# A change to a kernel

A Trainium2 kernel in raw Bass. Each change is traced through the code before it is run; then its result is given, and at the end why.

## The inputs

From the reference program:

~~~python
kernel_name = 'mk_hybrid_d1_jaxref_r4_4eb8dd'
~~~

The reference program's inputs, by name, type and shape:

~~~text
L0_attn_a_x: float32 [4, 1024, 256]
L0_attn_a_Wq: float32 [256, 256]
L0_attn_a_Wk: float32 [256, 256]
L0_attn_a_Wv: float32 [256, 256]
L0_attn_a_Wo: float32 [256, 256]
L0_attn_b_w_qkv: float32 [768, 256]
L0_attn_b_w_fc: float32 [256, 256]
L0_attn_b_b_fc: float32 [256]
L0_attn_b_gamma: float32 [256]
L0_attn_b_beta: float32 [256]
L0_ffn_norm_scale: float32 [256]
L0_ffn_gate_w: float32 [256, 8]
L0_ffn_gate_b: float32 [8]
L0_ffn_mlp1_w: float32 [8, 256, 1024]
L0_ffn_mlp1_b: float32 [8, 1024]
L0_ffn_mlp2_w: float32 [8, 512, 256]
L0_ffn_mlp2_b: float32 [8, 256]
~~~

## The kernel

This version passes the check below. Parts that the changes do not touch are left out, as marked.

~~~python
from contextlib import ExitStack
import concourse.bass as bass
from concourse import mybir
F32 = mybir.dt.float32
BF16 = mybir.dt.bfloat16
I32 = mybir.dt.int32
I16 = mybir.dt.int16
ALU = mybir.AluOpType
ACT = mybir.ActivationFunctionType
AX = mybir.AxisListType
P = 128
B, S, D = 4, 1024, 256
T = B * S
NT = T // P
# ... lines 15 to 21 left out
ROUND = 1.5 * 2 ** 23
# ... lines 23 to 29 left out
E, I = 8, 512
KI = I // P
LIMIT, ALPHA = 7.0, 1.702
MT = 2 * T // P + E - 1
SLOTS = MT * P
def paired(eng, count, body, lead=1):
# ... lines 36 to 58 left out
    def sb(self, name, shape, dt=F32):
        return self.ctx.enter_context(self.nc.sbuf_tensor(self.tag + name, shape, dt))
    def ps(self, name, shape, dt=F32):
        return self.ctx.enter_context(self.nc.psum_tensor(self.tag + name, shape, dt))
    def sem(self, name):
        s = self.ctx.enter_context(self.nc.semaphore(self.tag + name))
        if self.spent is not None:
            assert s.num not in [t.num for t in self.spent], "a spent semaphore is used again"
            self.spent.append(s)
        return s
# ... lines 69 to 79 left out
def project_qkv(nc, mem, g, x_dram, qk_dram):
# ... lines 81 to 101 left out
        mem.sem(s) for s in ("x_f", "st_f", "mv_f", "std_f", "rstd_f", "n_f", "tried"))
# ... lines 103 to 118 left out
    with nc.Block(no_gpsimd_drain=True) as block:
# ... lines 120 to 146 left out
        def _(pool):
            first_constants(pool, g)
            def pads(i):
                at = g["V"][:, 4 * i:4 * (i + 1), :, :, :].rearrange("p u k h c -> p (u k h) c")
                pool.memset(at[:, :, DK:PAD], 0.0).then_inc(pad_done, 1)
                pool.wait_ge(pad_done, i + 1)
                pool.memset(at[:, :, DK:DK + 1], 1.0)
            def step(c, s, first, last):
                for m in range(4):
                    slot = m % 2
                    pool.wait_ge(mid_done, 4 * c + m + 1)
                    pool.tensor_tensor(part[:, s, m, 2], rest[:, slot], part[:, s, m, 1],
                                       ALU.subtract).then_inc(lo_done, 1)
# ... lines 160 to 167 left out
        def _(act):
# ... lines 169 to 180 left out
            def turned(c, s):
                act.wait_ge(t_done, c + 1)
                act.copy(nT[:, s, 1, :], p_t[:, 1, :]).then_inc(nT1_done, 1)
# ... lines 184 to 191 left out
            def step(c, s, first, last):
                for m in range(4):
                    slot = m % 2
# ... lines 195 to 197 left out
                    act.copy(part[:, s, m, 0], p_qk[:, slot, :]).then_inc(hi_done, 1)
                    act.wait_ge(rest_done, 4 * c + m + 1)
                    act.copy(part[:, s, m, 1], rest[:, slot]).then_inc(mid_done, 1)
# ... lines 201 to 211 left out
        def _(dve):
            def statistics(c, s):
                for t in range(4):
                    last = dve.bn_stats(stats[:, t, :], tile_of(g["X"], c * 4 + t))
# ... lines 216 to 226 left out
                    last = dve.tensor_scalar(n[:, s, t, :], tile_of(g["X"], c * 4 + t), mv[:, s, t, 0:1],
                                             rstd[:, s, t:t + 1], ALU.subtract, ALU.mult)
                last.then_inc(n_done, 1)
            def first_maxima(c, slot):
                for k in first_items(c, slot):
                    _, hs, w, place = items[k]
                    dve.wait_ge(first_done, k + 1)
                    dve.tensor_reduce(g["mx"][:, hs[0]:hs[-1] + 1, place],
                                      p_first[:, k % 2, 0:w * len(hs)].rearrange("p (h w) -> p h w", w=w),
                                      AX.X, ALU.max).then_inc(first_read, 1)
# ... lines 237 to 253 left out
                    last = dve.tensor_scalar(n[:, 0, t, :], g["X"][:, t, :], mv[:, 0, t, 0:1],
                                             rstd[:, 0, t:t + 1], ALU.subtract, ALU.mult)
# ... lines 256 to 260 left out
            def step(c, s, first, last):
# ... lines 262 to 266 left out
                for m in range(4):
                    slot = m % 2
# ... lines 269 to 273 left out
                    dve.tensor_tensor(rest[:, slot], p_qk[:, slot, :], part[:, s, m, 0],
                                      ALU.subtract).then_inc(rest_done, 1)
# ... lines 276 to 381 left out
def attend_a(nc, mem, g, qk_dram, o_dram):
    items = sn_items()
    NI = len(items)
    AHEAD = 10
# ... lines 386 to 406 left out
    st_done, exp_done, mask_done, pv_done = (mem.sem(s) for s in ("st_d", "exp_d", "mask_d", "pv_d"))
# ... lines 408 to 411 left out
    def weights(kb, h, q0, q1):
        first = [S * (kb % 3) - P * sum(range(kb % 3)) for kb in range(4)] + [S, S + 4 * P, 2 * S - P, 2 * S + P]
        at = first[kb] - P * kb
# ... lines 415 to 417 left out
    with nc.Block(no_gpsimd_drain=True) as block:
        @block.sync
        def _(sp):
# ... lines 421 to 436 left out
            for m in range(4):
                for half in range(2):
                    sp.wait_ge(g["part_out"][half][m], 32 * (T // 1024))
# ... lines 440 to 461 left out
        def _(pool):
            later_constants(pool, g)
            def step(u, s, first, last):
                for kb in range(QB):
                    pool.wait_ge(exp_done, NS * u + ends[kb])
# ... lines 467 to 472 left out
        def _(act):
            def copy_out(u, c):
# ... lines 475 to 477 left out
                act.copy(OT[c], p_o[:, c, :]).then_inc(o_copied[c], 1)
# ... lines 479 to 482 left out
            def step(u, s):
                first = is_first(u)
                for i, (kb, h, n, a, b) in enumerate(steps):
# ... lines 486 to 488 left out
                    act.activation(weights(kb, slice(h, h + n), a, b),
                                   p_st[:, i % RING, 0:n * (b - a)].rearrange("p (n w) -> p n w", n=n),
                                   ACT.Exp, scale=DK ** -0.5).then_inc(exp_done, 1)
# ... lines 492 to 504 left out
        def _(dve):
# ... lines 506 to 508 left out
            def maxima(u, s):
                for k, (_, hs, w, place) in enumerate(items if u else []):
                    dve.wait_ge(sn_done, NI * (u - 1) + k + 1)
                    dve.tensor_reduce(mx[:, hs[0]:hs[-1] + 1, place],
                                      p_sn[:, (s + k) % RING, 0:w * len(hs)].rearrange("p (h w) -> p h w", w=w),
                                      AX.X, ALU.max).then_inc(sn_read, 1)
# ... lines 515 to 520 left out
                dve.tensor_scalar(mpart[:, 0], mx[:, :, 0:8], -1.0, None, ALU.mult).then_inc(mx_step, 1)
                dve.wait_ge(mx_step, 4 * u + 2)
                dve.scalar_tensor_tensor(out=mrest[:, :, :], in0=mx[:, :, 0:8], scalar=-1.0, in1=mpart[:, 0],
                                         op0=ALU.mult, op1=ALU.subtract).then_inc(mx_step, 1)
# ... lines 525 to 527 left out
                dve.tensor_tensor(mpart[:, 2], mrest[:, :, :], mpart[:, 1], ALU.subtract).then_inc(mp_done, 1)
# ... lines 529 to 531 left out
        def _(pe):
            def scores_by_query(u, s, k):
# ... lines 534 to 542 left out
                for h, qb, k0, kw, col in segments:
                    out = p_sn[:, (s + k) % RING, col:col + kw]
                    diagonal = k0 + kw == (qb + 1) * P
                    mm = pe.matmul(out, Qst[0:ROWS, s, h, qb * P:(qb + 1) * P], Kst[0:ROWS, s, h, k0:k0 + kw],
                                   start=True, stop=True, skip_group_check=True)
                    if diagonal:
                        mm = pe.matmul(p_sn[:, (s + k) % RING, col + kw - P:col + kw], g["identb"][:, :], g["maskb"][:, :],
                                       start=False, stop=True, skip_group_check=True)
                mm.then_inc(sn_done, 1)
            def maxima_by_row(u, s):
                pe.wait_ge(mp_done, u + 1)
                pe.transpose(turned_maxima(s), mpart[:, :, :, :].rearrange("p r h q -> p (r h q)"),
                             g["identb"][:, :]).then_inc(mr_done, 1)
            def scores_by_key(u, s, i):
                kb, h0, n, a, b = steps[i]
                if not (is_first(u) and i < RING):
                    pe.wait_ge(exp_done, NS * u + i + 1 - RING)
                for j in range(n):
                    mm = pe.matmul(p_st[:, i % RING, j * (b - a):(j + 1) * (b - a)],
                                   Kst[0:ROWS + MROWS, s, h0 + j, kb * P:(kb + 1) * P],
                                   Qst[0:ROWS + MROWS, s, h0 + j, a:b], start=True, stop=True, skip_group_check=True)
# ... lines 564 to 586 left out
            def step(u, s):
# ... lines 588 to 590 left out
                count = NI if left >= 2 else NI - AHEAD if left == 1 else 0
                for what in UNIT_ORDER:
                    if what == "s":
                        scores_by_key(u, s, i)
                        i += 1
                        if left == 1 and done == count and i == NS - 6:
                            maxima_by_row(u + 1, (s + 2) % 3)
                    elif what == "q":
                        k = AHEAD + done
                        if k < min(NI, AHEAD + count):
                            scores_by_query(u + 1, (s + 1) % 3, k)
                        elif done < count:
                            scores_by_query(u + 2, (s + 2) % 3, k - NI)
                        done = min(done + 1, count)
# ... lines 605 to 612 left out
def out_rows(nc, mem, g, o_dram, t_dram, acc):
    C = DK + 1
    DEEP, GROUP = 3, 4
# ... lines 616 to 634 left out
        mem.sem(s) for s in ("rows_d", "rec_d", "on_d", "to_d", "onT_d", "px_d", "x_d"))
    st_done, mv_done, root_done, inv_done, coef_done = (
        mem.sem(s) for s in ("st_d", "mv_d", "root_d", "inv_d", "coef_d"))
    n_done, t_done, added, tp_done, tT_done, l_done, x_out = (
        mem.sem(s) for s in ("n_d", "t_d", "added", "tp_d", "tT_d", "l_d", "x_out"))
# ... lines 640 to 646 left out
    def x_of(j):
        return g["X"][:, j, :]
    def turned_rows_of(q):
        b, at = 2 * q // QB, 2 * q % QB * P
        return o_dram[b * HG:(b + 1) * HG, :, at:at + 2 * P].rearrange("u (h c) t -> h c u t", c=PAD)
# ... lines 652 to 656 left out
    with nc.Block(no_gpsimd_drain=True) as block:
        @block.sync
        def _(sp):
# ... lines 660 to 670 left out
            def store(c):
                rows = slice(GROUP * c * P, GROUP * (c + 1) * P)
# ... lines 673 to 677 left out
                sp.dma_start(acc[rows, :].rearrange("(t p) d -> p t d", p=P),
                             g["X"][:, GROUP * c:GROUP * (c + 1), :]).then_inc(x_out, 16)
# ... lines 680 to 692 left out
            sp.dma_start(acc[T:T + P, :], g["X"][:, 0, :]).then_inc(x_out, 16)
# ... lines 694 to 697 left out
        def _(pe):
# ... lines 699 to 730 left out
            def logits(j):
# ... lines 732 to 734 left out
                for k in range(KD):
                    mm = pe.matmul(p_l[:, E * j:E * (j + 1)], tT[:, j % 2, k * P:(k + 1) * P], gw[:, k, :],
                                   start=(k == 0), stop=(k == KD - 1), skip_group_check=True)
# ... lines 738 to 750 left out
        def _(act):
            def out_turned(j):
# ... lines 753 to 755 left out
                act.copy(OnT[:, j % 2, :], p_o[:, 0:D]).then_inc(onT_done, 1)
            def deviations(c):
                at = slice(GROUP * c, GROUP * (c + 1))
                act.wait_ge(mv_done, c + 1)
                act.activation(root[:, 0, at], g["mv"][:, at, 1], ACT.Sqrt, bias=g["eps"][:, :]).then_inc(root_done, 1)
                act.activation(root[:, 1, at], g["mv"][:, at, 1], ACT.Sqrt, bias=g["eps2"][:, :], scale=1.0 + EPS
# ... lines 762 to 769 left out
            def turned(j):
# ... lines 771 to 773 left out
                act.copy(tT[:, j % 2, :], p_t[:, j % 2, 0:D]).then_inc(tT_done, 1)
# ... lines 775 to 786 left out
        def _(dve):
# ... lines 788 to 792 left out
            def attended(j):
# ... lines 794 to 797 left out
                dve.tensor_tensor(On[:, j % 2, :].rearrange("p (u h d) -> p u h d", u=HG, d=DK),
                                  rows[:, :, 0:HG * DK].rearrange("p u (h d) -> p u h d", d=DK),
                                  rec[:, j % 2, :].rearrange("p (u h) -> p u h", u=HG).unsqueeze(3).to_broadcast([P, HG, HG, DK]),
                                  ALU.mult).then_inc(on_done, 1)
            def add(j):
                dve.wait_ge(px_done, j + 1)
                dve.tensor_tensor(x_of(j), p_x[:, j % 2, 0:D], x_of(j), ALU.add).then_inc(x_done, 1)
# ... lines 805 to 814 left out
            def coefficients(c):
                at = slice(GROUP * c, GROUP * (c + 1))
                dve.wait_ge(root_done, 2 * c + 2)
                dve.reciprocal(inv[:, :, at], root[:, :, at]).then_inc(inv_done, 1)
                dve.wait_ge(inv_done, c + 1)
                dve.scalar_tensor_tensor(out=shift[:, at], in0=g["mv"][:, at, 0], scalar=-1.0, in1=inv[:, 0, at],
                                         op0=ALU.mult, op1=ALU.mult).then_inc(coef_done, 1)
                dve.tensor_tensor(inv[:, 1, at], inv[:, 1, at], root[:, 0, at], ALU.mult).then_inc(coef_done, 1)
            def scaled(j):
# ... lines 824 to 829 left out
                dve.scalar_tensor_tensor(out=t_of(j), in0=n_of(j), scalar=inv[:, 1, j:j + 1],
                                         in1=srep[:, :], op0=ALU.mult, op1=ALU.mult).then_inc(t_done, 1)
            for j in range(STEPS):
# ... lines 833 to 838 left out
                if 0 <= j - 2 < NT:
                    add(j - 2)
                    statistics(j - 2)
                if j % GROUP == 2 and 0 <= (j - 6) // GROUP < NT // GROUP:
                    coefficients((j - 6) // GROUP)
                if j % GROUP == 1 and 0 <= (j - 5) // GROUP < NT // GROUP:
                    moments((j - 5) // GROUP)
        @block.gpsimd
        def _(pool):
            for j in range(NT):
                pool.wait_ge(n_done, j + 1)
# ... lines 850 to 868 stand in the diff
    slot_row = mem.sb("slot_row", [P, Q], BF16)
    ramp_tile = mem.sb("ramp_tile", [P, MT, QQ], BF16)
    spread = mem.sb("spread", [P, 2, QQ, P], BF16)
    in_row = mem.sb("in_row", [P, 2, QQ, P], BF16)
    in_tile = mem.sb("in_tile", [P, 2, MT, QQ], BF16)
    marked = mem.sb("marked", [P, 2, MT, QQ], BF16)
    used = mem.sb("used", [P, MT])
    row = mem.sb("row", [P, 2, MT])
    wT = mem.sb("wT", [Q, P])
    diff = mem.sb("diff", [P, 3, NT])
    w = mem.sb("w", [P, 2, NT])
    p_l = g["p_l"]
    p_w = mem.ps("p_w", [P, 512])
    p_c = mem.ps("p_c", [P, 512])
# ... lines 883 to 890 stand in the diff
    with nc.Block(no_gpsimd_drain=True) as block:
        @block.sync
        def _(sp):
            sp.dma_start(g["b1"][:, :, :], g["mlp1_b"]).then_inc(b_in, 16)
            sp.wait_ge(wT_done, 1)
            sp.dma_start(w_dram.rearrange("(q p) o -> q (p o)", p=P), wT[:, :]).then_inc(w_out, 16)
            sp.wait_ge(b_in, 16)
            sp.wait_ge(w_out, 16)
        @block.scalar
        def _(act):
            act.wait_ge(diff_done, 1)
            act.activation(diff[:, 1, :], diff[:, 0, :], ACT.Exp).then_inc(exp_done, 1)
# ... lines 903 to 912 stand in the diff
            count = [0]
            def link(ins):
# ... lines 915 to 921 stand in the diff
            for r in range(2):
                top, place = best[:, r, :], best[:, 2 + r, :]
                link(dve.tensor_reduce(top, L[:, :, :], AX.X, ALU.max))
                link(dve.tensor_tensor(work[:, :, :], L[:, :, :], top.unsqueeze(2).to_broadcast([P, NT, E]), ALU.is_ge))
                link(dve.tensor_tensor(work[:, :, :], work[:, :, :], rev, ALU.mult))
                link(dve.tensor_reduce(place, work[:, :, :], AX.X, ALU.max))
                link(dve.tensor_tensor(oh[:, r], rev, place.unsqueeze(2).to_broadcast([P, NT, E]), ALU.is_equal))
                if r == 0:
                    link(dve.scalar_tensor_tensor(out=L[:, :, :], in0=oh[:, 0], scalar=NEG, in1=L[:, :, :],
                                                  op0=ALU.mult, op1=ALU.add))
            dve.tensor_tensor(picks[:, :, :], oh[:, 0].rearrange("p i e -> p e i"),
# ... lines 933 to 939 stand in the diff
            link(dve.tensor_scalar(diff[:, 2, :], diff[:, 1, :], 1.0, None, ALU.add))
# ... lines 941 to 999 stand in the diff
            dve.tensor_scalar(g["pick"][:, :], coded, 16, 2 * T - 1, ALU.logical_shift_right, ALU.bitwise_and
                              )
            link(dve.tensor_scalar(used[:, :], p_inv[:, 0:MT], 0.5, None, ALU.is_ge))
            dve.wait_ge(token_done, 1)
            link(dve.tensor_tensor(row[:, 0, :], g["token"][:, :], g["spare"][:, :], ALU.subtract))
            link(dve.tensor_tensor(row[:, 1, :], row[:, 0, :], used[:, :], ALU.mult))
            link(dve.tensor_tensor(g["result"][:, :], row[:, 1, :], g["spare"][:, :], ALU.add))
        @block.tensor
        def _(pe):
            pe.wait_ge(picks_done, 1)
# ... lines 1010 to 1029 stand in the diff
                      allow_small_or_imprecise_dtypes=True).then_inc(ramp_done, 1)
            pool.wait_ge(token_done, 1)
            for j in range(2):
                gather_rows(pool, g, t_dram, j)
def square_weights(g):
    return [g["X"][:, NT - 8 + 3 * k:NT - 5 + 3 * k, :] for k in range(KD)], g["X"][:, NT - 2:NT, :]
def load_square_weights(sp, g):
    wn, wfT = square_weights(g)
    w = g["w_qkv"].rearrange("(m k p) d -> k p m d", m=3, p=P)
    for k in range(KD):
# ... lines 1040 to 1049 left out
def experts(nc, mem, g, t_dram, w_dram, acc, spent, ahead):
# ... lines 1051 to 1072 left out
        mem.sem(s) for s in ("tp_d", "tT_d", "g_d", "l_d", "glu_d", "sig_d", "lin_d", "prod_d", "hid_d", "py_d", "yb_d", "y_d"))
    copied_g, copied_l = (mem.sem(s) for s in ("copied_g", "copied_l"))
    with nc.Block(no_gpsimd_drain=True) as block:
# ... lines 1076 to 1084 left out
        def _(pool):
# ... lines 1086 to 1090 left out
            def store(j):
# ... lines 1092 to 1094 left out
                pool.indirect_dma_start(out=acc, out_offset=bass.IndirectOffsetOnAxis(
                    ap=g["result"][:, j:j + 1], axis=0), in_=y[:, j % 2, :], in_offset=None, compute_op=ALU.add
                ).then_inc(y_out, 16)
            for j in range(MT + 4):
                if j < MT:
# ... lines 1100 to 1102 left out
            pool.wait_ge(y_out, 16 * MT)
        @block.tensor
        def _(pe):
# ... lines 1106 to 1113 left out
            def up(j, s, half, bank, copied_done, done, read, first):
# ... lines 1115 to 1117 left out
                for c in range(KI):
                    at = half * I + c * P
                    for k in range(KD):
                        mm = pe.matmul(bank[:, s, c * P:(c + 1) * P], copied[:, s, k, at:at + P],
                                       tT[:, s, k * P:(k + 1) * P], start=(k == 0), stop=(k == KD - 1))
                mm.then_inc(done, 1)
            def expert_of(j):
                return pe.value_load(g["expert"][0:1, bass.ds(j, 1)], min_val=0, max_val=E - 1)
# ... lines 1126 to 1151 left out
            down(MT - 1, 0, expert_of(MT - 1), False)
        @block.scalar
        def _(act):
            def rows(j, s, first):
# ... lines 1156 to 1158 left out
                act.copy(tT[:, s, :], p_t[:, 0:D]).then_inc(tT_done, 1)
            def copy_weights(j, s, first):
                e = act.value_load(g["expert"][0:1, bass.ds(j, 1)], min_val=0, max_val=E - 1)
                for half, read, copied_done in ((0, g_done, copied_g), (1, l_done, copied_l)):
                    if not first:
                        act.wait_ge(read, j - 1)
                    cols = slice(half * I, (half + 1) * I)
                    act.copy(copied[:, s, :, cols], g["w1"][:, bass.ds(e, 1), :, cols].rearrange("p a k n -> p (a k) n")
# ... lines 1167 to 1187 left out
            result(MT - 2, 1, False)
            result(MT - 1, 0, False)
        @block.vector
        def _(dve):
            def result(j, s, e, first):
# ... lines 1193 to 1197 left out
                dve.tensor_tensor(yb[:, s, :], p_y[:, s, 0:D], b2[:, bass.ds(e, 1), :].rearrange("p e n -> p (e n)"),
                                  ALU.add).then_inc(yb_done, 1)
            def expert_of(j):
                return dve.value_load(g["expert"][0:1, bass.ds(j, 1)], min_val=0, max_val=E - 1)
            even = [None]
            def step(j, s, first, last):
                e = dve.value_load(g["expert"][0:1, bass.ds(j, 1)], min_val=0, max_val=E - 1)
                def columns(t):
                    return t[:, s, :].rearrange("p (c n) -> p c n", c=KI)
                def bias(half):
                    return g["b1"][:, bass.ds(e, 1), half * KI:(half + 1) * KI].rearrange("p e c -> p (e c)").unsqueeze(2
                        ).to_broadcast([P, KI, P])
                dve.wait_ge(g_done, j + 1)
                dve.tensor_tensor(columns(glu), columns(p_g), bias(0), ALU.add).then_inc(g_read, 1)
# ... lines 1212 to 1216 left out
                dve.tensor_tensor(columns(lin), columns(p_l), bias(1), ALU.add).then_inc(l_read, 1)
# ... lines 1218 to 1220 left out
                dve.scalar_tensor_tensor(out=lin[:, s, :], in0=lin[:, s, :], scalar=1.0, in1=glu[:, s, :],
                                         op0=ALU.add, op1=ALU.mult).then_inc(prod_done, 1)
# ... lines 1223 to 1226 left out
                dve.tensor_tensor(hid[:, s, :], lin[:, s, :], sig[:, s, :], ALU.mult).then_inc(hid_done, 1)
# ... lines 1228 to 1231 left out
            result(MT - 1, 0, even[0], False)
def layer_b(nc, mem, g, acc_in, t_dram, acc):
# ... lines 1234 to 1253 left out
    p_w = mem.ps("p_w", [P, 2, 512])
# ... lines 1255 to 1258 left out
    RESIDUAL = ({2: (0, 1), 3: (2, 3, 4), 4: (5, 6, 7)}, {2: (0, 1, 2, 3), 3: (4, 5, 6, 7)})
# ... lines 1260 to 1263 left out
    st_done, mv_done, root_done, inv_done, coef_done = (
        [mem.sem(f"{s}{i}") for i in range(3)] for s in ("st_d", "mv_d", "root_d", "inv_d", "coef_d"))
    n_done, nb_done, xb_done, hn_done, hg_done, x2_done, n2_done, xn_done, t_done = (
        mem.sem(s) for s in ("n_d", "nb_d", "xb_d", "hn_d", "hg_d", "x2_d", "n2_d", "xn_d", "t_d"))
    ns_done, pv_done, vs_done = (mem.sem(s) for s in ("ns_d", "pv_d", "vs_d"))
    s_done, m_done, e_done, rec_done, mul_done, h_done = (
        mem.sem(s) for s in ("s_d", "m_d", "e_d", "rec_d", "mul_d", "h_d"))
# ... lines 1271 to 1277 left out
    def x_of(j):
        return g["X"][:, j, :]
# ... lines 1280 to 1285 left out
    def unit(i, b):
        if i == 0:
            return slice(4 * b, 4 * b + 4) if b < 2 else slice(QB * (b - 1), QB * b)
        if i == 1 or b < B - 1:
            return slice(QB * b, QB * (b + 1))
        at = QB * (B - 1) + QB // 2 * (b - B + 1)
        return slice(at, at + QB // 2)
# ... lines 1293 to 1300 left out
    with nc.Block(no_gpsimd_drain=True) as block:
        @block.sync
        def _(sp):
            def load(c):
                sp.dma_start(g["X"][:, 4 * c:4 * c + 4, :],
# ... lines 1306 to 1320 left out
            for c in range(NT // 4):
                rows = slice(4 * c * P, 4 * (c + 1) * P)
# ... lines 1323 to 1326 left out
                sp.dma_start(acc[rows, :].rearrange("(t p) d -> p t d", p=P),
                             g["X"][:, 4 * c:4 * c + 4, :]).then_inc(x_out, 16)
            sp.dma_start(acc[T:T + P, :], g["X"][:, 0, :]).then_inc(x_out, 16)
# ... lines 1330 to 1333 left out
        def _(pool):
            def add_bias(j):
                pool.wait_ge(w_done, IT * (j // QB) + 4)
                pool.tensor_tensor(n_of(j), n_of(j), bias[:, :], ALU.add).then_inc(nb_done, 1)
            def add_beta(j):
                pool.wait_ge(n_done, j + 1)
                pool.tensor_tensor(x_of(j), x_of(j), bet[:, :], ALU.add).then_inc(xb_done, 1)
            def times_gamma(j):
                pool.wait_ge(hn_done, j + 1)
                pool.tensor_tensor(h_of(j), h_of(j), gam[:, :], ALU.mult).then_inc(hg_done, 1)
            def add_normal(j):
                pool.wait_ge(n2_done, j + 1)
                pool.tensor_tensor(x_of(j), x_of(j), h_of(j), ALU.add).then_inc(xn_done, 1)
# ... lines 1347 to 1370 left out
        def _(act):
            def deviations(i, b):
                act.wait_ge(mv_done[i], b + 1)
                at = unit(i, b)
                var = g[("mv", "mv2", "mv")[i]][:, at, 1]
                act.activation(root[:, i, at], var, ACT.Sqrt, bias=g["eps"][:, :]).then_inc(root_done[i], 1)
# ... lines 1377 to 1392 left out
            def keys(b, i):
# ... lines 1394 to 1397 left out
                act.copy(gT[:, 0, half * 512:(half + 1) * 512], p_w[:, 0, :]).then_inc(wa_read, 1)
# ... lines 1399 to 1414 left out
            def turned_rows(p):
# ... lines 1416 to 1418 left out
                act.copy(turned_to(p), turned_in(p)).then_inc(tT_done, 1)
# ... lines 1420 to 1489 left out
        def _(dve):
# ... lines 1491 to 1497 left out
            def moments(i, b):
                dve.wait_ge(st_done[i], b + 1)
                at = unit(i, b)
                for j in range(at.start, at.stop):
                    ins = dve.bn_aggr(g[("mv", "mv2", "mv")[i]][:, j, :], g["st6"][:, j, :])
                ins.then_inc(mv_done[i], 1)
            def coefficients(i, b):
                at = unit(i, b)
                if i < 2:
                    dve.wait_ge(root_done[i], b + 1)
                    dve.reciprocal(inv[:, i, at], root[:, i, at]).then_inc(inv_done[i], 1)
                else:
                    dve.wait_ge(root_done[2], 2 * b + 2)
                    dve.reciprocal(inv[:, 2:4, at], root[:, 2:4, at]).then_inc(inv_done[2], 1)
                dve.wait_ge(inv_done[i], b + 1)
                if i == 2:
                    dve.tensor_tensor(inv[:, 3, at], inv[:, 3, at], root[:, 2, at], ALU.mult).then_inc(coef_done[2], 1)
                dve.scalar_tensor_tensor(out=shift[:, i, at], in0=g[("mv", "mv2", "mv")[i]][:, at, 0], scalar=-1.0,
                                         in1=inv[:, i, at], op0=ALU.mult, op1=ALU.mult).then_inc(coef_done[i], 1)
            def column_sums(b):
# ... lines 1518 to 1520 left out
                dve.tensor_tensor(nsum_rep[:, :, :], nsum[:, b % 2, :, 0:1].to_broadcast([P, KD, P]),
                                  nsum[:, b % 2, :, 1:2].to_broadcast([P, KD, P]), ALU.add).then_inc(ns_done, 1)
            def keys(b, i):
# ... lines 1524 to 1527 left out
                dve.tensor_copy(gT[:, 1, half * 512:(half + 1) * 512], p_w[:, 1, :]).then_inc(wd_read, 1)
# ... lines 1529 to 1531 left out
            def maximum(j):
                s = j % 2
                dve.wait_ge(s_done, j + 1)
                dve.tensor_reduce(small[:, s, 0:1], p_s[:, s], AX.XY, ALU.max, negate=True).then_inc(m_done, 1)
# ... lines 1536 to 1539 left out
            def weight_sum(j):
                s = j % 2
                dve.wait_ge(rec_done, j + 1)
                dve.tensor_tensor(small[:, s, 4:5], small[:, s, 2:3], small[:, s, 3:4], ALU.mult).then_inc(mul_done, 1)
            def attended(j):
# ... lines 1545 to 1551 left out
                dve.scalar_tensor_tensor(out=h_of(j), in0=vsum[:, b % 2, :], scalar=small[:, j % 2, 4:5], in1=n_of(j),
                                         op0=ALU.mult, op1=ALU.add).then_inc(h_done, 1)
# ... lines 1554 to 1556 left out
            def residual(j):
                dve.wait_ge(hg_done, j + 1)
                dve.wait_ge(xb_done, j + 1)
                dve.tensor_tensor(x_of(j), h_of(j), x_of(j), ALU.add).then_inc(x2_done, 1)
# ... lines 1561 to 1563 left out
            def scaled(j):
# ... lines 1565 to 1567 left out
                dve.scalar_tensor_tensor(out=t_of(j), in0=h_of(j), scalar=inv[:, 3, j:j + 1],
                                         in1=srep[:, :], op0=ALU.mult, op1=ALU.mult).then_inc(t_done, 1)
# ... lines 1570 to 1582 left out
            for b in range(B):
                last, back, front = QB * (b - 2), QB * (b - 1), QB * (b + 1)
                for q in range(QB):
# ... lines 1586 to 1598 left out
                    tiles = RESIDUAL[early].get(q, ()) if b >= 1 else ()
                    for i in tiles:
# ... lines 1601 to 1603 left out
                    for i in tiles:
# ... lines 1605 to 1663 left out
        def _(pe):
# ... lines 1665 to 1674 left out
            def turn(b, i):
# ... lines 1676 to 1678 left out
                for c in range(4):
                    mm = pe.transpose(p_w[:, i % 2, c * P:(c + 1) * P],
                                      n_of(QB * b + 4 * half + c)[:, k * P:(k + 1) * P], g["ident"][:, :])
                mm.then_inc(w_done, 1)
            def keys(b, i):
# ... lines 1684 to 1686 left out
                for k in range(KD):
                    mm = pe.matmul(p_w[:, i % 2, :], Mw[:, k, ko * P:(ko + 1) * P],
                                   nT[:, b % 2, k, half * 512:(half + 1) * 512], start=(k == 0), stop=(k == KD - 1))
                mm.then_inc(w_done, 1)
            def value_sum(b):
# ... lines 1692 to 1696 left out
                for k in range(KD):
                    mm = pe.matmul(p_v, nsum_rep[:, k, :], Nw[:, k, :], start=(k == 0), stop=(k == KD - 1),
                                   skip_group_check=True)
# ... lines 1700 to 1725 left out
            def logits(j):
                p = j // 2
                pe.wait_ge(tT_done, p + 1)
                for i in range(2):
                    for k in range(KD):
                        mm = pe.matmul(p_l[:, E * (j + i):E * (j + i + 1)],
                                       turned_to(p)[:, (2 * i + k) * P:(2 * i + k + 1) * P], gw[:, k, :],
                                       start=(k == 0), stop=(k == KD - 1), skip_group_check=True)
                mm.then_inc(l_done, 1)
            pe.wait_ge(g["wb_in"], 64)
            for i in range(2):
                if i:
                    pe.wait_ge(ww_read, 2)
                for k in range(KD):
                    for e in range(KD):
                        lhs = wn[e][:, 2 * i, k * P:(k + 1) * P]
                        rhs = wn[e][:, 1, :] if i == 0 else wfT[:, e, :]
                        mm = pe.matmul(p_w[:, k, 0:D], lhs, rhs, start=(e == 0), stop=(e == KD - 1))
# ... lines 1744 to 1778 left out
            logits(last + QB - 2)
            for i in range(0, QB, 2):
                turn_rows(back + i)
                if i:
                    logits(back + i - 2)
            logits(NT - 2)
def constants(mem, g):
    g["ident"] = mem.sb("ident", [P, P])
    g["identb"] = mem.sb("identb", [P, P], BF16)
# ... lines 1788 to 1797 stand in the diff
    g["spare"] = mem.sb("spare", [P, MT])
    g["set_done"], g["ident_done"], g["eps_done"] = (mem.sem(s) for s in ("set_done", "ident_done", "eps_done"))
def first_constants(pool, g):
    done = 0
    def made(ins):
        nonlocal done
        done += 1
        ins.then_inc(g["set_done"], 1)
    made(pool.memset(g["ident"][:, :], 0.0))
    pool.memset(g["eps"][:, :], EPS).then_inc(g["eps_done"], 1)
    made(pool.memset(g["identb"][:, :], 0.0))
    made(pool.memset(g["maskb"][:, :], 0.0))
    pool.wait_ge(g["set_done"], done)
    pool.affine_select(out=g["ident"][:, :], in_=g["ident"][:, :], compare_op=ALU.not_equal, fill=1.0, base=0,
                       pattern=[[-1, P]], channel_multiplier=1).then_inc(g["ident_done"], 1)
    pool.affine_select(out=g["identb"][:, :], in_=g["identb"][:, :], compare_op=ALU.not_equal, fill=1.0, base=0,
                       pattern=[[-1, P]], channel_multiplier=1).then_inc(g["ident_done"], 1)
# ... lines 1815 to 1820 stand in the diff
    pool.wait_ge(g["set_done"], 3 + 4)
    pool.affine_select(out=g["beforem"][:, :], in_=g["beforem"][:, :], compare_op=ALU.is_ge, fill=0.0, base=0,
                       pattern=[[-1, P]], channel_multiplier=1)
    for name, base, by_row, step, count in (("rev", E, 0, -1, E), ("ramp", 0, 0, 1, P), ("spare", T, 1, 0, MT)):
        pool.iota(g[name][:, :], pattern=[[step, count]], base=base, channel_multiplier=by_row,
                  allow_small_or_imprecise_dtypes=True)
    pool.iota(g["code"][:, :], pattern=[[P, 2 * NT]], base=2 * P * 2 * NT, channel_multiplier=1)
def program(nc, a, out):
    g = dict(a)
    qk_dram = nc.dram_tensor("qk_parts", [2, U, 3 * DK, HG, S], BF16).ap()
    o_dram = nc.dram_tensor("o_rows", [U, P, S], F32).ap()
    t_dram = nc.dram_tensor("t_rows", [T, D], F32).ap()
    w_dram = nc.dram_tensor("pick_weights", [2 * T, 1], F32).ap()
    x_dram = nc.dram_tensor("x_rows", [T + P, D], F32).ap()
    with ExitStack() as whole:
        keep = Mem(nc, whole)
        g["X"] = keep.sb("X", [P, NT, D])
# ... lines 1838 to 1862 left out
        g["token"] = keep.sb("token", [P, MT], I32)
        g["result"] = keep.sb("result", [P, MT], I32)
        g["pick"] = keep.sb("pick", [P, MT], I32)
        g["expert"] = keep.sb("expert", [P, MT], I32)
        g["wt"] = keep.sb("wt", [P, MT])
# ... lines 1868 to 1885 left out
def laid_out(inputs):
# ... lines 1887 to 1893 left out
    return {
        "x": v["attn_a_x"].reshape(T, D),
        "WqT": by_dim(v["attn_a_Wq"].T), "WkT": by_dim(v["attn_a_Wk"].T), "WvT": c(v["attn_a_Wv"].T), "WoT": c(v["attn_a_Wo"].T),
        "w_qkv": c(v["attn_b_w_qkv"]), "w_fcT": c(v["attn_b_w_fc"].T),
# ... lines 1898 to 1903 left out
def kernel(**inputs):
# ... lines 1905 to 1910 left out
    out = nc.dram_tensor("out", (T + P, D), F32, kind="ExternalOutput").ap()
    program(nc, aps, out)
    r = run_bass_kernel_spmd(nc, [{f"in_{k}": a for k, a in arrays.items()}], core_ids=[0])
    return r.results[0]["out"][:T].reshape(B, S, D)
~~~

## The check

Each version is built for the chip and then run in the instruction-level simulator with its race detector on. The run must end, and the outputs must be finite and agree with the reference within bounds. A version can fail by a data race, a semaphore race, a deadlock, NaN or inf, wrong values, a read of memory that it has not written, or a refusal by the build. The simulator fills memory that was never written with NaN and refuses most reads of bytes that still belong to an earlier tile. The race detector takes semaphore waits and drains, with what follows from them, as order. Queue order serves between TensorE's matmuls and transposes, except in the row-tile case below; on another engine it does not order a compute instruction's write after an earlier compute instruction's read, whatever the distance. It also counts as data races, when nothing orders them, two engines on one PSUM bank and 32-partition quadrant, reads included; two matmuls from different row tiles of one tiling mode into one bank and quadrant; and two Pool instructions in which different Q7 cores both read or both write the same 16 partitions, the cores being counted from each operand's start partition. A wait on an engine's compute instruction covers its earlier compute instructions. Most reads of SBUF or PSUM bytes last written under another tensor's name are refused, padding included.

## Change 1, to the kernel above

~~~diff
--- before.py
+++ after.py
@@ -850,19 +850,19 @@
                 pool.tensor_tensor(x_of(j), x_of(j), n_of(j), ALU.add).then_inc(added, 1)
 def rank(nc, mem, g, t_dram, w_dram):
     Q = 2 * NT
-    QQ = 8
+    QQ = 16
+    BOUNDS = (0, 8, 24, 40, 56, 64)
+    GROUPS = len(BOUNDS) - 1
     L = mem.sb("L", [P, NT, E])
-    work = mem.sb("work", [P, NT, E])
+    work = mem.sb("work", [P, NT, E], BF16)
     oh = mem.sb("oh", [P, 2, NT, E])
     chosen = mem.sb("chosen", [P, 2, NT, E])
     best = mem.sb("best", [P, 4, NT])
     picks = mem.sb("picks", [P, E, NT], BF16)
-    so_far = mem.sb("so_far", [P, E, NT], BF16)
+    so_far = mem.sb("so_far", [P, E + 1, NT], BF16)
     cum = mem.sb("cum", [P, E, NT])
-    upto = mem.sb("upto", [P, E + 1])
     cnt = mem.sb("cnt", [P, 5, E])
-    tiles = mem.sb("tiles", [P, MT, E])
-    fslot = mem.sb("fslot", [P, MT])
+    passed = mem.sb("passed", [P, E], BF16)
     slot = mem.sb("slot", [P, Q])
     whole_tile = mem.sb("whole_tile", [P, Q])
     slot_tile = mem.sb("slot_tile", [P, Q], BF16)
@@ -883,8 +883,8 @@
     p_e = mem.ps("p_e", [P, 512])
     p_inv = mem.ps("p_inv", [P, 512])
     chain, = (mem.sem(s) for s in ("chain",))
-    diff_done, exp_done, picks_done, far_done, counts_done = (
-        mem.sem(s) for s in ("diff_d", "exp_d", "picks_d", "far_d", "cnt_d"))
+    diff_done, exp_done, picks_done, far_done, counts_done, passed_done, expert_done = (
+        mem.sem(s) for s in ("diff_d", "exp_d", "picks_d", "far_d", "cnt_d", "passed_d", "expert_d"))
     b_in, ramp_done, slots_done, spread_done, row_done, tile_done, mark_done, inv_done, token_done = (
         mem.sem(s) for s in ("b_in", "ramp_d", "slots_d", "spread_d", "row_d", "tile_d", "mark_d", "inv_d", "token_d"))
     w_done, wt_done, wT_done, w_out = (mem.sem(s) for s in ("w_d", "wt_d", "wT_d", "w_out"))
@@ -903,10 +903,11 @@
             act.wait_ge(wt_done, 1)
             act.copy(wT[:, :], p_w[0:Q, 0:P]).then_inc(wT_done, 1)
             act.wait_ge(slots_done, 1)
-            for k in range(Q // QQ):
+            for k in range(GROUPS):
+                n = BOUNDS[k + 1] - BOUNDS[k]
                 if k >= 2:
                     act.wait_ge(row_done, k - 1)
-                act.copy(spread[:, k % 2], slot_row[:, QQ * k:QQ * (k + 1)].unsqueeze(2).to_broadcast([P, QQ, P])
+                act.copy(spread[:, k % 2, 0:n], slot_row[:, BOUNDS[k]:BOUNDS[k + 1]].unsqueeze(2).to_broadcast([P, n, P])
                          ).then_inc(spread_done, 1)
         @block.vector
         def _(dve):
@@ -915,7 +916,7 @@
                 count[0] += 1
                 ins.then_inc(chain, 1)
                 dve.wait_ge(chain, count[0])
-            dve.memset(upto[:, 0:1], 0.0)
+            dve.memset(so_far[:, 0, :], 0.0)
             link(dve.tensor_tensor(L[:, :, :], p_l[:, 0:NT * E].rearrange("p (i e) -> p i e", e=E),
                                    g["gb"][:, :].unsqueeze(1).to_broadcast([P, NT, E]), ALU.add))
             rev = g["rev"][:, :].unsqueeze(1).to_broadcast([P, NT, E])
@@ -933,7 +934,7 @@
                               oh[:, 1].rearrange("p i e -> p e i"), ALU.add).then_inc(picks_done, 1)
             dve.tensor_tensor(diff[:, 0, :], best[:, 1, :], best[:, 0, :], ALU.subtract).then_inc(diff_done, 1)
             dve.wait_ge(picks_done, 1)
-            dve.tensor_tensor_scan(so_far[:, :, :].rearrange("p e i -> p (e i)"), g["ones"][:, 0:E * NT],
+            dve.tensor_tensor_scan(so_far[:, 1:E + 1, :].rearrange("p e i -> p (e i)"), g["ones"][:, 0:E * NT],
                                    picks[:, :, :].rearrange("p e i -> p (e i)"), 0.0, ALU.mult, ALU.add
                                    ).then_inc(far_done, 1)
             dve.wait_ge(exp_done, 1)
@@ -941,59 +942,57 @@
             link(dve.reciprocal(w[:, 0, :], diff[:, 2, :]))
             dve.tensor_tensor(w[:, 1, :], w[:, 0, :], diff[:, 1, :], ALU.mult).then_inc(w_done, 1)
             dve.wait_ge(counts_done, 1)
-            link(dve.tensor_copy(upto[:, 1:E + 1], p_e[:, 0:E]))
-            link(dve.tensor_tensor(cnt[:, 0, :], upto[:, 1:E + 1], upto[:, 0:E], ALU.subtract))
-            link(dve.tensor_scalar(cnt[:, 0, :], cnt[:, 0, :], 1.0 / P, 0.5 - 0.5 / P, ALU.mult, ALU.add))
-            link(dve.tensor_scalar(cnt[:, 0, :], cnt[:, 0, :], ROUND, None, ALU.add))
-            link(dve.tensor_scalar(cnt[:, 1, :], cnt[:, 0, :], ROUND, None, ALU.subtract))
+            link(dve.tensor_scalar(cnt[:, 0, :], p_e[:, 0:E], 1.0 / P, 0.5 - 0.5 / P, ALU.mult, ALU.add))
+            link(dve.tensor_scalar(cnt[:, 1, :], cnt[:, 0, :], ROUND, ROUND, ALU.add, ALU.subtract))
             link(dve.tensor_tensor_scan(cnt[:, 2, :], g["ones"][:, 0:E], cnt[:, 1, :], 0.0, ALU.mult, ALU.add))
+            dve.tensor_scalar(passed[:, :], cnt[:, 2, :], float(T), g["spare"][:, 0:1], ALU.add, ALU.is_le
+                              ).then_inc(passed_done, 1)
             link(dve.tensor_tensor(cnt[:, 3, :], cnt[:, 2, :], cnt[:, 1, :], ALU.subtract))
-            link(dve.scalar_tensor_tensor(out=cnt[:, 4, :], in0=cnt[:, 3, :], scalar=float(P), in1=upto[:, 0:E],
+            link(dve.scalar_tensor_tensor(out=cnt[:, 4, :], in0=cnt[:, 3, :], scalar=float(P), in1=p_e[:, 2 * E:3 * E],
                                           op0=ALU.mult, op1=ALU.subtract))
             link(dve.tensor_tensor(cum[:, :, :], p_c[:, 0:E * NT].rearrange("p (e i) -> p e i", e=E),
                                    cnt[:, 4, :].unsqueeze(2).to_broadcast([P, E, NT]), ALU.add))
-            for r in range(2):
-                dve.tensor_tensor(chosen[:, r], oh[:, r], cum[:, :, :].rearrange("p e i -> p i e"), ALU.mult
-                                  ).then_inc(chain, 1)
-            count[0] += 2
-            dve.wait_ge(chain, count[0])
+            link(dve.tensor_tensor(chosen[:, :, :, :], oh[:, :, :, :],
+                                   cum[:, :, :].rearrange("p e i -> p i e").unsqueeze(1).to_broadcast([P, 2, NT, E]), ALU.mult))
             link(dve.tensor_reduce(slot[:, :], chosen[:, :, :, :].rearrange("p r i e -> p (r i) e"), AX.X, ALU.add))
             link(dve.tensor_scalar(whole_tile[:, :], slot[:, :], 1.0 / P, 0.5 / P - 0.5, ALU.mult, ALU.add))
-            link(dve.tensor_scalar(whole_tile[:, :], whole_tile[:, :], ROUND, None, ALU.add))
-            link(dve.tensor_scalar(whole_tile[:, :], whole_tile[:, :], ROUND, None, ALU.subtract))
-            dve.scalar_tensor_tensor(out=slot_row[:, :], in0=whole_tile[:, :], scalar=-float(P), in1=slot[:, :],
+            link(dve.tensor_scalar(slot_tile[:, :], whole_tile[:, :], ROUND, ROUND, ALU.add, ALU.subtract))
+            dve.scalar_tensor_tensor(out=slot_row[:, :], in0=slot_tile[:, :], scalar=-float(P), in1=slot[:, :],
                                      op0=ALU.mult, op1=ALU.add).then_inc(slots_done, 1)
-            link(dve.tensor_copy(slot_tile[:, :], whole_tile[:, :]))
             dve.wait_ge(ramp_done, 1)
+            def at(k):
+                return slice(BOUNDS[k], BOUNDS[k + 1]), k % 2, BOUNDS[k + 1] - BOUNDS[k]
             def tiles_of(k):
-                at, s = slice(QQ * k, QQ * (k + 1)), k % 2
+                picks_at, s, n = at(k)
                 if k >= 2:
                     dve.wait_ge(mark_done, k - 1)
-                dve.tensor_tensor(in_tile[:, s], slot_tile[:, at].unsqueeze(1).to_broadcast([P, MT, QQ]),
-                                  ramp_tile[:, :, :], ALU.is_equal).then_inc(tile_done, 1)
+                dve.tensor_tensor(in_tile[:, s, :, 0:n], slot_tile[:, picks_at].unsqueeze(1).to_broadcast([P, MT, n]),
+                                  ramp_tile[:, :, 0:n], ALU.is_equal).then_inc(tile_done, 1)
             def rows_of(k):
+                picks_at, s, n = at(k)
                 dve.wait_ge(spread_done, k + 1)
-                dve.tensor_tensor(in_row[:, k % 2], spread[:, k % 2], g["ramp"][:, :].unsqueeze(1).to_broadcast([P, QQ, P]),
+                dve.tensor_tensor(in_row[:, s, 0:n], spread[:, s, 0:n], g["ramp"][:, :].unsqueeze(1).to_broadcast([P, n, P]),
                                   ALU.is_equal).then_inc(row_done, 1)
             def marks_of(k):
-                at, s = slice(QQ * k, QQ * (k + 1)), k % 2
-                dve.wait_ge(tile_done, k + 1)
-                dve.tensor_tensor(marked[:, s], in_tile[:, s], g["marks"][:, at].unsqueeze(1).to_broadcast([P, MT, QQ]),
-                                  ALU.mult).then_inc(mark_done, 1)
-            tiles_of(0)
-            tiles_of(1)
-            for k in range(Q // QQ):
+                picks_at, s, n = at(k)
                 if k >= 2:
                     dve.wait_ge(inv_done, k - 1)
+                dve.wait_ge(tile_done, k + 1)
+                dve.tensor_tensor(marked[:, s, :, 0:n], in_tile[:, s, :, 0:n],
+                                  g["marks"][:, picks_at].unsqueeze(1).to_broadcast([P, MT, n]), ALU.mult
+                                  ).then_inc(mark_done, 1)
+            tiles_of(0)
+            for k in range(GROUPS):
                 marks_of(k)
+                if k == 0:
+                    tiles_of(1)
                 rows_of(k)
-                if k + 2 < Q // QQ:
+                if k + 2 < GROUPS:
                     tiles_of(k + 2)
-            link(dve.tensor_tensor(tiles[:, :, :], g["ramp"][:, 0:MT].unsqueeze(2).to_broadcast([P, MT, E]),
-                                   cnt[:, 2, :].unsqueeze(1).to_broadcast([P, MT, E]), ALU.is_ge))
-            link(dve.tensor_reduce(fslot[:, :], tiles[:, :, :], AX.X, ALU.add))
-            link(dve.tensor_scalar(g["expert"][:, :], fslot[:, :], float(E - 1), None, ALU.min))
-            dve.wait_ge(inv_done, Q // QQ)
+                if k == 0:
+                    dve.wait_ge(expert_done, 1)
+                    dve.tensor_scalar(g["expert"][0:1, :], p_w[0:1, 2 * P:2 * P + MT], float(E - 1), None, ALU.min)
+            dve.wait_ge(inv_done, GROUPS)
             coded = p_inv[:, 0:MT].bitcast(I32)
             dve.tensor_scalar(g["token"][:, :], coded, 16, T - 1, ALU.logical_shift_right, ALU.bitwise_and
                               ).then_inc(token_done, 1)
@@ -1010,20 +1009,28 @@
             pe.matmul(p_c[:, 0:E * NT], g["beforem"][:, :], picks[:, :, :].rearrange("p e i -> p (e i)"),
                       start=True, stop=False)
             pe.wait_ge(far_done, 1)
-            pe.matmul(p_e[:, 0:E], g["onesb"][:, :], so_far[:, :, NT - 1], start=True, stop=True)
-            pe.matmul(p_c[:, 0:E * NT], g["onesb"][:, :], so_far[:, :, :].rearrange("p e i -> p (e i)"),
+            pe.matmul(p_e[:, 0:E], g["onesb"][:, :], so_far[:, 1:E + 1, NT - 1], start=True, stop=False, skip_group_check=True)
+            pe.matmul(p_e[:, 0:E], g["minusb"][:, :], so_far[:, 0:E, NT - 1], start=False, stop=True, skip_group_check=True)
+            pe.matmul(p_e[:, 2 * E:3 * E], g["onesb"][:, :], so_far[:, 0:E, NT - 1], start=True, stop=True,
+                      skip_group_check=True)
+            pe.matmul(p_c[:, 0:E * NT], g["onesb"][:, :], so_far[:, 1:E + 1, :].rearrange("p e i -> p (e i)"),
                       start=False, stop=True).then_inc(counts_done, 1)
             pe.wait_ge(w_done, 1)
             pe.transpose(p_w[0:Q, 0:P], w[:, :, :].rearrange("p r i -> p (r i)"), g["ident"][:, :]
                          ).then_inc(wt_done, 1)
-            for q in range(Q):
-                k, i, s = q // QQ, q % QQ, q // QQ % 2
-                if i == 0:
-                    pe.wait_ge(mark_done, k + 1)
-                    pe.wait_ge(row_done, k + 1)
-                mm = pe.matmul(p_inv[:, 0:MT], in_row[:, s, i, :], marked[:, s, :, i], start=(q == 0), stop=(q == Q - 1))
-                if i == QQ - 1:
-                    mm.then_inc(inv_done, 1)
+            pe.wait_ge(passed_done, 1)
+            for e in range(E):
+                mm = pe.matmul(p_w[0:1, 2 * P:2 * P + MT], passed[:, e:e + 1], g["identb"][:, 0:MT],
+                               start=(e == 0), stop=(e == E - 1), skip_group_check=True)
+            mm.then_inc(expert_done, 1)
+            for k in range(GROUPS):
+                pe.wait_ge(mark_done, k + 1)
+                pe.wait_ge(row_done, k + 1)
+                for q in range(BOUNDS[k], BOUNDS[k + 1]):
+                    i = q - BOUNDS[k]
+                    mm = pe.matmul(p_inv[:, 0:MT], in_row[:, k % 2, i, :], marked[:, k % 2, :, i],
+                                   start=(q == 0), stop=(q == Q - 1))
+                mm.then_inc(inv_done, 1)
         @block.gpsimd
         def _(pool):
             pool.iota(ramp_tile[:, :, :], pattern=[[1, MT], [0, QQ]], base=0, channel_multiplier=0,
@@ -1788,10 +1795,11 @@
     g["maskb"] = mem.sb("maskb", [P, P], BF16)
     g["beforem"] = mem.sb("beforem", [P, P], BF16)
     g["onesb"] = mem.sb("onesb", [P, P], BF16)
+    g["minusb"] = mem.sb("minusb", [P, P], BF16)
     g["ones"] = mem.sb("ones", [P, E * NT])
     g["eps"] = mem.sb("eps", [P, 1])
     g["eps2"] = mem.sb("eps2", [P, 1])
-    g["rev"] = mem.sb("rev", [P, E])
+    g["rev"] = mem.sb("rev", [P, E], BF16)
     g["ramp"] = mem.sb("ramp", [P, P], BF16)
     g["code"] = mem.sb("code", [P, 2 * NT], I16)
     g["marks"] = g["code"][:, :].bitcast(BF16)
@@ -1815,6 +1823,7 @@
     pool.affine_select(out=g["maskb"][:, :], in_=g["maskb"][:, :], compare_op=ALU.is_ge, fill=NEG, base=0,
                        pattern=[[-1, P]], channel_multiplier=1)
 def later_constants(pool, g):
+    pool.memset(g["minusb"][:, :], -1.0)
     for name, value in (("beforem", -1.0), ("onesb", 1.0),
                         ("ones", 1.0), ("eps2", EPS * EPS)):
         pool.memset(g[name][:, :], value).then_inc(g["set_done"], 1)
~~~

### Trace

1. Hunks in order.
 - `rank` buffers: QQ 8→16, `BOUNDS` (0,8,24,40,56,64), five groups; `work` becomes bf16; `so_far` gains a leading row; `upto`, `tiles`, `fslot` go; `passed` [P,8] bf16 arrives.
 - Semaphores: `passed_done`, `expert_done` added.
 - Scalar: `spread` filled per group of n.
 - Vector: memset of `so_far[:, 0, :]`, scan into rows 1..8, rewritten counts and rounding, `passed`, merged `chosen`, reordered group loop, `g["expert"][0:1]` read from `p_w[0:1, 256:327]`.
 - Tensor: three matmuls into `p_e`, eight matmuls into `p_w[0:1, 256:327]`, regrouped `p_inv` loop.
 - Constants: `minusb`, `rev` bf16, unsignalled memset of `minusb`.

2. Space. `spread` and `in_row` go from 2·8·128·2 = 4096 to 8192 bytes each; `ramp_tile` from 1136 to 2272; `in_tile` and `marked` from 2272 to 4544 each. `tiles` (71·8·4 = 2272) and half of `work` go away. Net growth is near 10 KiB per partition. The other tenants of the SBUF are partly left out, so the total cannot be formed.

3. `so_far` row 0. Does a writer precede its readers? `dve.memset(so_far[:, 0, :], 0.0)` stands first on the vector queue. PE reads `so_far[:, 0:E, NT - 1]` after `pe.wait_ge(far_done, 1)`, which the later scan raises; that wait covers the memset. Every row 1..8 comes from the scan itself.

4. `p_e` values. With S_e the running total after expert e, the first pair gives onesᵀS_e − onesᵀS_(e−1), the expert's count. The per-partition totals reach at most 64, exact in bf16. Columns 16:24 get the earlier total, formerly `upto[:, 0:E]`. The third matmul's `start=True` clears bits over the bank, but the first group has already ended, and clearing leaves data alone. The `scalar_tensor_tensor` has `cnt` in SBUF and only `p_e` in PSUM, so one PSUM tensor input. The waits on `counts_done` precede all vector reads.

5. Is `minusb` settled before PE uses it? Its memset precedes memsets that raise `set_done`, and the pool waits `3 + 4`. The use is in `rank`, after `attend_a` and `out_rows`; a later pool instruction with a semaphore covers it.

6. Rounding and rank. `ROUND, ROUND, ALU.add, ALU.subtract` does both steps in one instruction; VectorE computes in fp32, so the result is the integer. Tile numbers to 70 fit bf16. `rev` holds 1..8, and `work` holds 0, 1 or those: exact. `chosen` reads `oh` and `cum` after linked producers.

7. `passed`. The second scalar `g["spare"][:, 0:1]` is T + p, and the first gives cnt2 + T, so `is_le` is cnt2 ≤ p. The matmul with `identb[:, 0:MT]` turns that into column t, and eight sums count the experts already passed, as the removed `is_ge` and `tensor_reduce` did. 256 + 71 = 327 ≤ 512 columns. Stationary [128,1] and moving [128,71], both bf16, are legal. Only partition 0 of `expert` is written; the printed reads are `g["expert"][0:1, bass.ds(j, 1)]`.

8. Group loop, first trip. `tiles_of(0)` raises `tile_done` 1; `marks_of(0)` needs that; `tiles_of(1)` needs nothing; `rows_of(0)` waits `spread_done` 1; `tiles_of(2)` waits `mark_done` 1; then `expert_done` 1. PE reaches the expert matmuls after `passed_done`, raised well before, so no cycle. Middle trip k = 2: `marks_of(2)` waits `inv_done` 1, which covers PE's reads of `marked` and `in_row` slot 0; `rows_of(2)` waits `spread_done` 3, whose filler waited `row_done` 1. Last trip k = 4 has n = 8 and `inv_done` reaches 5 = GROUPS. `in_tile` slot reuse waits `mark_done` k − 1. PE waits `mark_done` and `row_done` k + 1 for each group. This part is sound.

9. Who else touches the bank of `p_w`? It is [P, 512] fp32, 2048 bytes, exactly one bank. `pe.transpose(p_w[0:Q, 0:P], ...)` raises `wt_done`. ScalarE then runs `act.wait_ge(wt_done, 1)` and `act.copy(wT[:, :], p_w[0:Q, 0:P])`, reading partitions 0–63, quadrants 0 and 1, and raises `wT_done`. Next on PE comes `pe.wait_ge(passed_done, 1)` and eight writes to `p_w[0:1, 256:327]`: same bank, quadrant 0, other columns.

10. Does `passed_done` imply that the copy has ended? It is raised by the vector engine on `passed`. Before it the vector waits are `chain`, `picks_done`, `exp_done` and `counts_done`. Only `exp_done` comes from ScalarE, and it belongs to the `Exp` ahead of the copy. `wT_done` is awaited only by `sp.wait_ge(wT_done, 1)` in the printed block. `spread_done` would cover the copy, but the vector engine waits on it first in `rows_of(0)`, after `passed`. PE waits on it nowhere; its `row_done` wait comes after the expert matmuls.

11. Could the time gap save it? The vector chain from `w_done` to `passed_done` is four small instructions, but that is timing, not order; and the detector takes only waits and drains with what follows from them. The Trainium skill's PSUM page says collisions are judged by bank × quadrant, with disjoint columns of the bank still colliding. In the earlier code PE's only write to `p_w` in `rank` was the transpose, so this access pair is new.

12. The vector read of `p_w[0:1, 256:327]` against the same copy: it follows `rows_of(0)`, whose `spread_done` 1 comes after the copy on ScalarE, so that pair is ordered. It also waits `expert_done`, which covers PE's writes.

13. Weighing. Values, waits and operands check out. The one gap is PE's expert matmuls against ScalarE's `p_w` copy, one bank and quadrant 0, with no wait between them on any schedule. The forecast is a data race by PSUM bank conflict; the unseen space total is the lesser doubt.

Verdict before the run: it fails with a data race (chance of passing: 5 in 100).

### Result

The version failed with a data race.

~~~text
PsumBankConflict: PSUM bank conflict (core 0): PE WRITE(r1_p_w) and the earlier Activation READ(r1_p_w) both use PSUM bank 1, partitions 0-31, and nothing orders them: the earlier instruction is Activation instruction #907 and engine PE is only synchronized with Activation instructions through #906.
Prior Instruction I-11128 : ACT TensorCopy wait:S[r1_wt_d]>=1 out=[dt.float32@r1_wT_set:[[128, 64], [1, 128]]] in=[dt.float32@r1_p_w_set:[[512, 64], [1, 128]]]  update:S[r1_wT_d]++1
Current Instruction I-11256 :  PE Matmult wait:S[r1_passed_d]>=1 out=[dt.float32@r1_p_w_set+256:[[512, 1], [1, 71]]] in=[dt.bfloat16@identb_set:[[128, 128], [1, 71]], dt.bfloat16@r1_passed_set:[[8, 128], [1, 1]]] start_tensor_calc=True stop_tensor_calc=False tile_size=(128, 32) tile_position=(0, 0) 
~~~

## Trying a fix

Steps 9 and 10 found it: Activation #907 is the copy I-11128 out of `p_w`, PE's I-11256 is the first expert matmul, and #906 is as far as PE's waits reach. The repair must make PE wait for `wT_done`, which that copy raises.

~~~diff
--- before.py
+++ after.py
@@ -1019,4 +1019,5 @@
             pe.transpose(p_w[0:Q, 0:P], w[:, :, :].rearrange("p r i -> p (r i)"), g["ident"][:, :]
                          ).then_inc(wt_done, 1)
+            pe.wait_ge(wT_done, 1)
             pe.wait_ge(passed_done, 1)
             for e in range(E):
~~~

The wait puts the copy before all eight expert matmuls. It adds no cycle: the copy needs only `wt_done`, which PE's preceding transpose raises. `wT_done` rises once, so SP's wait and PE's share it safely, and no space is added. The vector read of the expert columns already waits on `expert_done`. What remains is a second fault hidden behind the first, such as a left-out reader of `expert` beyond partition 0; the printed lines show none. Chance of passing: 88 in 100.

The patched version passed the check.

The run confirms that the added `pe.wait_ge(wT_done, 1)` is enough for the check; the patched version was not run on a chip. The patch cures the fault and gives up only the overlap of the expert matmuls with the copy: the `p_inv` matmuls already waited for `row_done`, which follows that copy. The forecast's left-out reader of `expert` was a guess; the pass shows none failing. The try's "must" is too strong: a wait on `wT_done` by the vector engine before it writes `passed` would order the same pair.

## Why change 1 failed

The check decides the case: two engines on one PSUM bank and 32-partition quadrant need an order between them that follows from waits or drains, reads included, even at disjoint columns. The Trainium skill's PSUM page has the same rule and reports PSUM_COLLISION and wrong reads when such accesses overlap, so a chip is exposed; whether they overlap there was not measured. Before the change, no later PE write to `p_w` in `rank` needed ordering.

The trace in hindsight. Steps 9 and 10 decided it. Step 2's "Net growth is near 10 KiB" is low. Added: 8192 + 1136 + 4544 + 256 + 64 + 16 = 14208 bytes. Removed: 2272 + 284 + 36 + 512 + 16 = 3120. The net is 11088 bytes, about 10.8 KiB.

Step 2's open total and step 5's ordering of `minusb`, which leaned on left-out lines, are settled for this check by the patched version, which keeps both. The trace named no second fault, and the run showed none.

To carry over. When a change adds an access to a PSUM bank, such as new TensorE output in spare columns, list every other engine's access to that bank and quadrant and find the waits or drains that order each pair. A wait on a third engine helps only if that engine's signal itself comes after the access in question.
